# A change to a kernel

A Trainium2 kernel in Tile for eight cores. Each change is traced through the code before it is run; then its result is given, and at the end why.

## The inputs

From the reference program:

~~~python
kernel_name = 'mk_perceiver_d1_seqx_r2_588161'
~~~

The reference program's inputs, by name, type and shape, before any split over the cores:

~~~text
x: bfloat16 [1, 512, 512]
ctx_1024: bfloat16 [1, 8192, 512]
L0_xattn_Wq: bfloat16 [512, 512]
L0_xattn_bq: bfloat16 [512]
L0_xattn_Wk: bfloat16 [512, 512]
L0_xattn_bk: bfloat16 [512]
L0_xattn_Wv: bfloat16 [512, 512]
L0_xattn_bv: bfloat16 [512]
L0_xattn_Wo: bfloat16 [512, 512]
L0_xattn_bo: bfloat16 [512]
L0_attn_w_qkv: bfloat16 [512, 1536]
L0_attn_proj_matrix: bfloat16 [16, 32, 128]
L0_attn_w_out: bfloat16 [512, 512]
L0_attn_b_out: bfloat16 [512]
L0_ffn_W1: bfloat16 [2048, 512]
L0_ffn_b1: bfloat16 [2048]
L0_ffn_W2: bfloat16 [512, 2048]
L0_ffn_b2: bfloat16 [512]
~~~

## The kernel

This version passes the check below. Parts that the changes do not touch are left out, as marked.

~~~python
from concourse import mybir
import concourse.bass as bass
from concourse.masks import make_identity
BF = mybir.dt.bfloat16
F32 = mybir.dt.float32
AF = mybir.ActivationFunctionType
ALU = mybir.AluOpType
AX = mybir.AxisListType
MAGIC = 12582912.0
GROUPS = [list(range(8))]
AXES = ("core_a", "core_b", "hbm")
def input_shard_spec():
    return {
        "x": (None, AXES, None),
        "ctx_1024": (None, AXES, None),
        "L0_attn_proj_matrix": (AXES, None, None),
# ... lines 17 to 19 left out
def kernel(tc, ins, outs):
    nc = tc.nc
    ins = {k: v[:] for k, v in ins.items()}
    x = ins["x"][0]
    ctx = ins["ctx_1024"][0]
# ... lines 25 to 28 left out
    PE, DVE = mybir.EngineType.PE, mybir.EngineType.DVE
    def gather(dst, src, pattern, mode="repeat", stream=None):
        with tc.collective(replica_groups=GROUPS, shared_outs=[dst], sems=1, stream=stream) as cc:
            (recv,) = cc.sems
            inc = cc.remote_dma_broadcast_einops(dst, src, remote_sem=recv, **{mode: pattern})
            cc.wait_inc(recv, inc, acquire=[dst])
    with (
        tc.sbuf_pool(name="const", bufs=1) as cp,
        tc.sbuf_pool(name="work", bufs=1) as wp,
        tc.sbuf_pool(name="small", bufs=3) as sp,
        tc.sbuf_pool(name="probs", bufs=LAG + 2) as pp,
        tc.sbuf_pool(name="xchg", bufs=2) as xp,
        tc.manual_schedule(engines={PE, DVE}),
    ):
        pool = tc.psum_pool(name="ps", bufs=1)
        ps = pool.__enter__()
        rows = lambda t: t.rearrange("(t p) n -> p t n", p=128)
        x_own = cp.tile([64, 512], BF, name="x_own")
        ctx_sb = cp.tile([128, 8, 512], BF, name="ctx_sb", tag="ctx")
        wq = cp.tile([128, 4, 512], BF, name="wq", tag="wq")
        wk = cp.tile([128, 4, 512], BF, name="wk", tag="wk")
        wv = cp.tile([128, 4, 512], BF, name="wv", tag="wv")
        wo = cp.tile([128, 4, 512], BF, name="wo")
        wout = cp.tile([128, 4, 512], BF, name="wout")
        w1 = cp.tile([128, 2, 512], BF, name="w1")
        w2 = cp.tile([128, 4, 256], BF, name="w2")
        wqkv = cp.tile([128, 4, 3, 64], BF, name="wqkv")
        proj = cp.tile([128, 128], BF, name="proj")
        brow = cp.tile([24, 128], BF, name="brow")
        bq_r = cp.tile([1, 512], BF, name="bq_r")
        bv_b = cp.tile([128, 512], BF, name="bv_b")
        bo_r = cp.tile([1, 512], BF, name="bo_r")
        bout_r = cp.tile([1, 512], BF, name="bout_r")
        b2b = cp.tile([128, 256], BF, name="b2b")
        dma = nc.sync.dma_start
        dma(out=x_own[:], in_=x)
        dma(out=ctx_sb[:, 0:2, :], in_=rows(ctx[0:256, :]))
        dma(out=wq[:, :, 0:256], in_=rows(ins["L0_xattn_Wq"])[:, :, 0:256])
        dma(out=wk[:, :, 0:256], in_=rows(ins["L0_xattn_Wk"])[:, :, 0:256])
        dma(out=bq_r[:], in_=ins["L0_xattn_bq"].unsqueeze(0))
        for e in range(2):
            dma(out=brow[0:8, 64 * e:64 * e + 64], in_=ins["L0_xattn_bk"].rearrange("(t p) -> t p", p=64))
        dma(out=brow[8:24, :], in_=ins["L0_ffn_b1"].rearrange("(t p) -> t p", p=128))
        for t in range(1, 4):
            dma(out=ctx_sb[:, 2 * t:2 * t + 2, :], in_=rows(ctx[t * 256:(t + 1) * 256, :]))
        pid = nc.sync.partition_id()
        def late_loads(after):
            def dma(**kw):
                d = nc.sync.dma_start(**kw)
                tc.add_manual_dep(d.ins, after.ins.name,
                                  mybir.DependencyInfo(mybir.DependencyClass.Sync, mybir.DependencyReason.DATA),
                                  reason="after the first queries")
            dma(out=wv[:], in_=rows(ins["L0_xattn_Wv"]))
            dma(out=bv_b[:], in_=ins["L0_xattn_bv"].unsqueeze(0).to_broadcast([128, 512]))
            dma(out=wq[:, :, 256:512], in_=rows(ins["L0_xattn_Wq"])[:, :, 256:512])
            dma(out=wk[:, :, 256:512], in_=rows(ins["L0_xattn_Wk"])[:, :, 256:512])
            dma(out=w1[:], in_=rows(ins["L0_ffn_W1"]))
            dma(out=w2[:], in_=rows(ins["L0_ffn_W2"]))
            for k in range(2):
                dma(out=proj[64 * k:64 * k + 64, :], in_=ins["L0_attn_proj_matrix"].rearrange("h d f -> (h d) f"))
            dma(out=wo[:], in_=rows(ins["L0_xattn_Wo"]))
            dma(out=wout[:], in_=rows(ins["L0_attn_w_out"]))
            dma(out=bo_r[:], in_=ins["L0_xattn_bo"].unsqueeze(0))
            dma(out=bout_r[:], in_=ins["L0_attn_b_out"].unsqueeze(0))
            for hf in range(2):
                dma(out=b2b[64 * hf:64 * hf + 64, :],
                    in_=ins["L0_ffn_b2"][hf * 256:(hf + 1) * 256].unsqueeze(0).to_broadcast([64, 256]))
            for k in range(3):
                dma(out=wqkv[:, :, k, :], in_=rows(ins["L0_attn_w_qkv"])[:, :, bass.ds(pid * 64 + k * 512, 64)])
        wsrc = cp.tile([128, 512], BF, name="wsrc")
        nc.vector.memset(wsrc[:], 0.0)
        ident = cp.tile([128, 128], BF, name="ident")
        make_identity(nc, ident[:])
        mhalf = cp.tile([128, 1], F32, name="mhalf")
        nc.gpsimd.memset(mhalf[:], -0.5)
        magic = cp.tile([128, 1], F32, name="magic")
        nc.gpsimd.memset(magic[:], MAGIC)
        ones_r = cp.tile([1, 128], BF, name="ones_r")
        nc.gpsimd.memset(ones_r[:], 1.0)
        vt = cp.tile([128, 8, 16, 64], BF, name="vt")
        ones_c = cp.tile([128, 32], BF, name="ones_c")
        nc.gpsimd.memset(ones_c[:], 1.0)
        identf = cp.tile([128, 128], F32, name="identf")
        ident255 = cp.tile([128, 128], F32, name="ident255")
        onesf = cp.tile([128, 128], F32, name="onesf")
        perm = cp.tile([128, 2, 2, 32], BF, name="perm")
        va = cp.tile([128, 4, 2, 33], BF, name="va")
        one32 = cp.tile([128, 128], BF, name="one32")
        neg1 = cp.tile([128, 1], F32, name="neg1")
        nc.gpsimd.memset(neg1[:], -1.0)
        full1 = cp.tile([128, 512], BF, name="full1")
        def late_constants():
            nc.gpsimd.tensor_copy(identf[:], ident[:])
            nc.gpsimd.tensor_scalar(ident255[:], ident[:], 1.0 / 255.0, 0.0, ALU.mult, ALU.add)
            nc.gpsimd.memset(onesf[:], 1.0)
            nc.gpsimd.tensor_copy(perm[:], ident[:].rearrange("p (a n c) -> p n a c", a=2, n=2))
            nc.gpsimd.memset(va[:], 1.0)
            nc.gpsimd.memset(full1[:], 1.0)
            nc.gpsimd.memset(one32[:], 0.0)
            for r in range(4):
                nc.gpsimd.memset(one32[32 * r:32 * r + 1, :], 1.0)
        def bank(shape, dt=F32, name="t"):
            return ps.tile(shape, dt, name=name, tag="s", bufs=3)
        warm_t = {}
        def warm(n, cols=512):
            w = warm_t["w"]
            for _ in range(n):
                nc.tensor.matmul(w[:, 0:cols], wsrc[:, 0:128], wsrc[:, 0:cols], start=True, stop=True)
        def layernorm_stats(src):
            P = src.shape[0]
            mv = sp.tile([P, 2], F32, name="mv")
            st = sp.tile([P, 6], F32, name="st")
            nc.vector.bn_stats(st[:], src)
            nc.vector.bn_aggr(mv[:], st[:])
            ve = sp.tile([P, 1], F32, name="ve")
            nc.vector.tensor_scalar(ve[:], mv[:, 1:2], 1e-5, None, ALU.add)
            rs = sp.tile([P, 1], F32, name="rs")
            nc.gpsimd.tensor_tensor(rs[:], ve[:], mhalf[0:P, :], ALU.pow)
            return mv, rs
        def transpose_rows(dst, src):
            tp = bank([128, 4, 64], BF, "tp")
            for d in range(4):
                nc.tensor.transpose(tp[:, d, :], src[:, d * 128:(d + 1) * 128], ident[0:64, 0:64])
            nc.vector.tensor_copy(dst, tp[:])
        warm_t["w"] = bank([128, 512])
        warm(9)
        mv, rs = layernorm_stats(x_own[:])
        xn = wp.tile([64, 512], BF, name="xn", tag="n1")
        nc.vector.tensor_scalar(xn[:], x_own[:], mv[:, 0:1], rs[:, 0:1], ALU.subtract, ALU.mult)
# ... lines 158 to 165 left out
        def evac(eng, dst, src, bias=None):
            if eng is nc.vector:
                if bias is None:
                    nc.vector.tensor_copy(dst, src)
                else:
                    nc.vector.tensor_scalar(dst, src, bias, None, ALU.add)
            else:
                nc.scalar.activation(dst, src, AF.Identity, bias=0.0 if bias is None else bias)
        def ctx_transpose(t, tp, eng):
            for d in range(4):
                nc.tensor.transpose(tp[:, d, :], ctx_sb[:, t, d * 128:(d + 1) * 128], ident[:])
            evac(eng, ctxT[:, :, t % 2, t // 2, :], tp[:, 0:4, :])
        def q_first():
            p = ps.tile([128, 2, 64], F32, name="pq", tag="pj")
            for pr in range(2):
                for d in range(-1, 4):
                    for e in range(2):
                        o, c = slice(64 * e, 64 * e + 64), slice(64 * pr, 64 * pr + 64)
                        if d < 0:
                            nc.tensor.matmul(p[o, pr, :], bq_r[:, c], ones_r[:, 0:64], start=True, stop=False)
                        else:
                            nc.tensor.matmul(p[o, pr, :], wq[:, d, c], xnT[:, d, :], start=False, stop=d == 3)
            ready = nc.vector.tensor_copy(q_own[:], p[:])
            late_loads(ready)
            gather(qTa[:], q_own[:], "R p g f -> S p g R f")
        bank_of = ["pj"]
        def q_rest():
            p = ps.tile([128, 3, 64], F32, name="pq", tag=bank_of[0])
            for g in range(3):
                for d in range(-1, 4):
                    for e in range(2):
                        o, k = slice(64 * e, 64 * e + 64), 128 * (g + 1) + 64 * e
                        if d < 0:
                            nc.tensor.matmul(p[o, g, :], bq_r[:, k:k + 64], ones_r[:, 0:64], start=True, stop=False)
                        else:
                            nc.tensor.matmul(p[o, g, :], wq[:, d, k:k + 64], xnT[:, d, :], start=False, stop=d == 3)
# ... lines 202 to 204 left out
            gather(qTb[:], q_ownb[:].rearrange("p g k f -> p (g k) f"), "R p g f -> S p g R f")
        def k_proj(pr, k0=0, n=4, tag=None, eng=nc.vector):
            p = ps.tile([128, 512], F32, name="pk", tag=tag or bank_of[0])
            for d in range(4):
                for e in range(2):
                    nc.tensor.matmul(p[64 * e:64 * e + 64, 0:128 * n], wk[:, d, 64 * pr:64 * pr + 64],
# ... lines 211 to 213 left out
        def v_proj(u, hf):
            p = ps.tile([128, 2, 256], F32, name="pv", tag=bank_of[0])
            for t in range(2):
                for d in range(4):
                    for e in range(2):
                        nc.tensor.matmul(p[64 * e:64 * e + 64, t, :], ctxT[:, d, t, u, 64 * e:64 * e + 64],
                                         wv[:, d, 256 * hf:256 * hf + 256], start=d == 0, stop=d == 3)
            bv = bv_b[:, 256 * hf:256 * hf + 256].rearrange("p (h c) -> p h c", h=8)
            nc.vector.tensor_tensor(vt[:, 2 * u:2 * u + 2, 8 * hf:8 * hf + 8, 0:32], p[:].rearrange("p t (h c) -> p t h c", h=8),
                                    bv.unsqueeze(1).to_broadcast([128, 2, 8, 32]), ALU.add)
        zT = cp.tile([128, 4, 64], BF, name="zT")
# ... lines 225 to 228 left out
        def score4(j):
            pr, kp = j // 4, j % 4
            s = [bank([128, 2, 512], name="s") for _ in range(2)]
            q = (qTa[:, pr] if pr < 2 else qTb[:, pr - 2]).rearrange("p r f -> p (r f)")
            for e in range(2):
                for h in range(2):
                    r = 64 * e + 32 * h
                    nc.tensor.matmul(s[e][:, h, :], kT[r:r + 32, pr, kp, :], q[r:r + 32, :], start=True, stop=True)
# ... lines 237 to 239 left out
        nc.tensor.transpose(tb[:], brow[:], ident[0:24, 0:24])
        q_first()
        nc.vector.tensor_copy(bcol[:], tb[:])
        nc.scalar.copy(vt[:, :, :, 32:64], ones_c[:].unsqueeze(1).unsqueeze(1).to_broadcast([128, 8, 16, 32]))
        for t in range(8):
            tag = "s" if t in (0, 1, 3, 6) else "pj" if t == 5 else "acc"
            tp = bank([128, 4, 128], BF, "tp") if tag == "s" else ps.tile([128, 4, 128], BF, name="tp", tag=tag)
            ctx_transpose(t, tp, (nc.vector, nc.scalar)[t % 2])
# ... lines 248 to 253 left out
        wfull = [cp.tile([128, 8, 1024], BF, name=f"w{i}full") for i in (1, 2)]
        wmx = cp.tile([128, 2], F32, name="wmx")
        def diag(dst, idn, col):
            P = col.shape[0]
            nc.vector.tensor_scalar(dst, idn[0:P, 0:P], col, None, ALU.mult)
        wm = wp.tile([128, 2, 2], F32, name="wm")
        wmg = wp.tile([128, 8, 2, 2], F32, name="wmg")
        dgw = wp.tile([128, 2, 128], F32, name="dgw", tag="dg")
        def weight_absmax(i, h):
            w = (w1, w2)[i]
            a = w.shape[1] // 2
            nc.vector.tensor_reduce(wm[:, i, h:h + 1], w[:, a * h:a * h + a, :], AX.XY, ALU.max, apply_absolute_value=True)
            if i and h:
                gather(wmg[:], wm[:], "R p w h -> S p R w h", stream="w")
        def weight_diag():
            nc.vector.tensor_reduce(wmx[:], wmg[:].rearrange("p r w h -> p w r h"), AX.XY, ALU.max)
            for i in range(2):
                diag(dgw[:, i, :], identf, wmx[:, i:i + 1])
        def weight_scales():
            pm = ps.tile([128, 2, 128], F32, name="pm", tag="pj")
            for i in range(2):
                nc.tensor.matmul(pm[:, i, :], onesf[:], dgw[:, i, :], start=True, stop=True)
            m = sp.tile([128, 2], F32, name="wgm")
            nc.vector.tensor_reduce(m[:], pm[:], AX.X, ALU.max)
            nc.vector.tensor_scalar(wscale[:], m[:], 1.0 / 127.0, 1e-8, ALU.mult, ALU.max)
            nc.vector.reciprocal(winv[:], wscale[:])
            for i, w in enumerate((w1, w2)):
                flat = w[:].rearrange("p a b -> p (a b)")
                q0 = wp.tile([128, 1024], F32, name="q0", tag="hs0")
                nc.gpsimd.tensor_scalar(q0[:], flat, winv[:, i:i + 1], MAGIC, ALU.mult, ALU.add)
                nc.gpsimd.tensor_scalar(flat, q0[:], -MAGIC, 1.0, ALU.add, ALU.mult)
        def weight_clip(i):
            flat = (w1, w2)[i][:].rearrange("p a b -> p (a b)")
            nc.vector.tensor_scalar(flat, flat, 127.0, -127.0, ALU.min, ALU.max)
        wT = [wp.tile([128, 4, 256], BF, name="w1T", tag="wt0"), wp.tile([128, 2, 512], BF, name="w2T", tag="wt1")]
        def weight_transpose(i, c):
            w = (w1, w2)[i]
            a = w.shape[1]
            tp = ps.tile([128, a, 128], BF, name="tp", tag="pj")
# ... lines 293 to 300 stand in the diff
            nc.scalar.activation(pt[:], sc_t.pop(i)[:], AF.Exp, scale=SCALE)
            pt_t[i] = pt
        def weigh(i):
            pr, kt = steps[i]
            if kt == 7 and pr >= 5 and f"z{pr - 5}" not in done:
                emit(f"z{pr - 5}")
            if kt == 7 and pr < 6:
                late = 12 if pr < 5 else 8
                work.append((f"z{pr}", 0, 602, now + late, lambda: z_sum(pr)))
                for j in range(2):
                    work.append((f"z{pr}{j}", 0, 604, now + late + 1 + 2 * j, lambda j=j: z_div(pr, j)))
# ... lines 312 to 317 left out
            if kt == 7:
                busy_dve(598)
                snd = xp.tile([128, 8, 64], BF, name="snd", bufs=3)
                (nc.scalar.copy if pr == 7 else nc.vector.tensor_copy)(snd[:].rearrange("p a b -> p (a b)"), acc_t.pop(pr)[:])
                rcv_t[pr] = xp.tile([128, 8, 64], BF, name="rcv", bufs=5)
                gather(rcv_t[pr][:], snd[:], "R p S f -> S p R f", mode="rearrange")
        def z_sum(pr):
            zs_t[pr] = sp.tile([128, 64], F32, name="zs")
            nc.vector.tensor_reduce(zs_t[pr][:], rcv_t.pop(pr)[:].rearrange("p r f -> p f r"), AX.X, ALU.add)
        def z_div(pr, j):
            g, o, zs, r = pr // 2, 64 * (pr % 2), zs_t[pr], slice(64 * j, 64 * j + 32)
            nc.vector.reciprocal(rec[r, pr, :], zs[64 * j + 32:64 * j + 64, :])
            nc.vector.tensor_tensor(zT[o + 32 * j:o + 32 * j + 32, g, :], zs[r, :], rec[r, pr, :], ALU.mult)
        work = [("Q1", 700, 1060, 3, q_rest), ("const", 0, 0, 0, late_constants)]
        for t in range(4):
            work.append((f"V{t}0", 1052, 598, (1, 2, 4, 5)[t], lambda t=t: v_proj(t, 0)))
            work.append((f"V{t}1", 1052, 598, 19 + 3 * t, lambda t=t: v_proj(t, 1)))
        for p in range(1, 8):
            work.append((f"K{p}", 1052, 658, (0, 0, 7, 13, 16, 31, 36, 39)[p], lambda p=p: k_proj(p, 0, 4)))
# ... lines 337 to 339 left out
        for i, n in ((0, 4), (1, 2)):
            for c in range(n):
                work.append((f"wt{i}{c}", 200 * (i + 1), 200 * (i + 1), 32 + 2 * c + 9 * i, lambda i=i, c=c: weight_transpose(i, c)))
        EXP, MM, SW = 904, 263, 109
        pe, mode, nxt, now = 0, "s", 0, 0
# ... lines 345 to 355 left out
        def emit(name):
# ... lines 357 to 361 left out
            done.add(item[0])
            if item[1]:
                spend(item[1], "t" if name[:2] == "wt" else "a", free[bank_of[0]])
# ... lines 365 to 382 left out
        for j in range(32):
# ... lines 384 to 395 left out
            for nm in late:
                if nm not in done:
                    emit(nm)
# ... lines 399 to 411 left out
                elif av:
                    next_weigh()
                else:
                    early = min((w for w in work if w[0][0] in "KV" and w[1]), key=lambda w: w[3], default=None)
                    if early is None or max(pe, free["pj"] if nxt else min(free.values())) + early[1] + SW > limit:
                        break
                    emit(early[0])
        for w in [w for w in work if w[1]]:
            emit(w[0])
        while nxt < 64:
# ... lines 422 to 427 stand in the diff
            tps = tpool.__enter__()
            def bank(shape, dt=F32, name="t", tag="b"):
                return tps.tile(shape, dt, name=name, tag=tag, bufs=5)
            wt = tps.tile([128, 256], F32, name="warm", bufs=1)
            def warm(n):
# ... lines 433 to 448 stand in the diff
                for r in range(8):
                    nc.tensor.matmul(zp[:], perm[:].rearrange("p n a c -> p (n a c)"), rcv[:, r, :], start=r == 0, stop=r == 7)
# ... lines 451 to 626 stand in the diff
            hg = [wp.tile([128, 512], F32, name=f"hg{c}", tag=f"hg{c}") for c in range(2)]
            mh = wp.tile([128, 2, 4], F32, name="mh")
            def hidden(k):
                hp = bank([128, 4, 64], F32, "hp")
                for jj in range(4):
# ... lines 632 to 638 stand in the diff
                                               ALU.mult, ALU.add)
                nc.scalar.activation(hg[k // 2][:, k % 2 * 256:k % 2 * 256 + 256], h.rearrange("p a b -> p (a b)"), AF.Gelu)
            def hidden_range(k):
                g = hg[k // 2][:, k % 2 * 256:k % 2 * 256 + 256]
                nc.vector.tensor_reduce(mh[:, 0, k:k + 1], g, AX.X, ALU.max)
                nc.vector.tensor_reduce(mh[:, 1, k:k + 1], g, AX.X, ALU.min, negate=True)
            hidden(0)
            hidden(1)
            for k in range(2, 4):
                hidden_range(k - 2)
                hidden(k)
            for k in range(2, 4):
# ... lines 651 to 661 stand in the diff
            nc.vector.tensor_scalar(uh[0][:], hg[0][:], sh[:, 1:2], MAGIC, ALU.mult, ALU.add)
            clip_low(m, sh)
            s2 = wp.tile([128, 1], F32, name="s2")
            nc.vector.tensor_tensor(s2[:], sh[:, 0:1], wscale[:, 1:2], ALU.mult)
            hq = [wp.tile([128, 8, 64], BF, name=f"hq{c}", tag=f"wt{c}") for c in range(2)]
            yp = bank([128, 256], F32, "yp")
            for c in range(2):
                flat = hq[c][:].rearrange("p a b -> p (a b)")
                nc.vector.tensor_scalar(flat, uh[c][:], sh[:, 3:4], -MAGIC, ALU.max, ALU.add)
                if c == 0:
                    clip_high(sh)
                nc.vector.tensor_scalar(flat, flat, sh[:, 4:5], None, ALU.min)
                for jj in range(8):
                    j = 8 * c + jj
                    for hf in range(2):
                        o = (j % 2) * 512 + hf * 256
                        nc.tensor.matmul(yp[64 * hf:64 * hf + 64, :], hq[c][:, jj, :], wfull[1][:, j // 2, o:o + 256],
                                         start=j == 0, stop=j == 15)
            y = wp.tile([128, 256], BF, name="y")
            nc.vector.scalar_tensor_tensor(y[:], yp[:], s2[:, 0:1], x2[:], ALU.mult, ALU.add)
            ov = out.rearrange("(r t) (h c) -> h t r c", t=64, h=2)
            yg = cp.tile([128, 8, 256], BF, name="yg", tag="ctx")
            for hf in range(2):
                o = slice(64 * hf, 64 * hf + 64)
                gather(yg[o], y[o, :], "R p f -> S p R f", stream=("w", None)[hf])
# ... lines 687 to 690 left out
        def denominators_range():
            fl = wp.tile([128, 2], F32, name="fl")
            nc.vector.tensor_reduce(fl[:, 0:1], rec[:], AX.XY, ALU.max)
            nc.vector.tensor_reduce(fl[:, 1:2], rec[:], AX.XY, ALU.min, negate=True)
            flg = wp.tile([128, 8, 2], F32, name="flg")
            gather(flg[:], fl[:], "R p f -> S p R f", stream="w")
            return flg
        def denominators_diag(flg):
            fm = wp.tile([128, 2], F32, name="fm")
            nc.vector.tensor_reduce(fm[:], flg[:].rearrange("p r f -> p f r"), AX.X, ALU.max)
            dg = wp.tile([128, 2, 128], F32, name="dgf")
            for i in range(2):
                diag(dg[:, i, :], identf, fm[:, i:i + 1])
            return dg
        def denominators_safe(dg, pm):
            for i in range(2):
                nc.tensor.matmul(pm[:, i, :], onesf[:], dg[:, i, :], start=True, stop=True)
            m = wp.tile([128, 2], F32, name="mf")
            nc.vector.tensor_reduce(m[:], pm[:], AX.X, ALU.max)
# ... lines 710 to 712 left out
            nc.vector.tensor_tensor(ok[:, 2:3], ok[:, 0:1], ok[:, 1:2], ALU.mult)
            oki = wp.tile([128, 1], mybir.dt.int32, name="oki")
            nc.vector.tensor_copy(oki[:], ok[:, 2:3])
            return oki
        def attention_with_max():
# ... lines 718 to 722 left out
            pool = tc.psum_pool(name="psm", bufs=1)
            ps = pool.__enter__()
            def bank(shape, dt=F32, name="t"):
                return ps.tile(shape, dt, name=name, tag="s", bufs=3)
            mloc = wp.tile([128, 4, 16], F32, name="mloc")
            for pr in range(8):
                run = wp.tile([128, 2, 512], F32, name="run", tag="hg0")
                for kt in range(8):
                    s = bank([128, 2, 512], F32, "s")
# ... lines 732 to 736 left out
                for h in range(2):
                    tp = bank([128, 4, 128], F32, "tpm")
                    for b in range(4):
                        nc.tensor.transpose(tp[:, b, :], run[:, h, b * 128:(b + 1) * 128], identf[:])
                    nc.vector.tensor_reduce(mloc[:, :, 2 * pr + h], tp[:], AX.X, ALU.max)
            mall = wp.tile([128, 8, 64], F32, name="mall", tag="hs1")
            gather(mall[:], mloc[:].rearrange("p b h -> p (b h)"), "R p f -> S p R f")
            mx = wp.tile([128, 64], F32, name="mxall")
            nc.vector.tensor_reduce(mx[:], mall[:].rearrange("p r f -> p f r"), AX.X, ALU.max)
            mneg = wp.tile([128, 4, 16], BF, name="mneg")
            nc.vector.tensor_scalar(mneg[:].rearrange("p b h -> p (b h)"), mx[:], -1.0, None, ALU.mult)
            tp = bank([16, 4, 128], BF, "tpn")
            for b in range(4):
                nc.tensor.transpose(tp[:, b, :], mneg[:, b, :], ident[:])
            mrow = wp.tile([128, 512], BF, name="mrow", tag="n1")
            nc.vector.memset(mrow[:], 0.0)
            nc.vector.tensor_copy(mrow[0:16, :], tp[:].rearrange("p b q -> p (b q)"))
            sel = wp.tile([128, 16, 128], BF, name="sel", tag="hg0")
            nc.vector.tensor_copy(sel[:], ident[:, 0:16].unsqueeze(2).to_broadcast([128, 16, 128]))
            for pr in range(8):
                acc = ps.tile([128, 512], F32, name="acc", tag="acc")
                for kt in range(8):
                    s = bank([128, 2, 512], F32, "s")
# ... lines 760 to 763 left out
                    nc.scalar.activation(pt[:], s[:], AF.Exp, scale=SCALE)
# ... lines 765 to 767 left out
                snd = xp.tile([128, 8, 64], BF, name="snd", bufs=3)
                nc.vector.tensor_copy(snd[:].rearrange("p a b -> p (a b)"), acc[:])
                rcv_t[pr] = xp.tile([128, 8, 64], BF, name="rcv", bufs=5)
# ... lines 771 to 776 left out
        oki = tail(True)
# ... lines 778 to 781 left out
~~~

## The check

Each version is built for the chip and then run in the instruction-level simulator with its race detector on. The run must end, and the outputs must be finite and agree with the reference within bounds. A version can fail by a data race, a semaphore race, a deadlock, NaN or inf, wrong values, a read of memory that it has not written, or a refusal by the build. The simulator fills memory that was never written with NaN and refuses most reads of bytes that still belong to an earlier tile. Tile gives a tile its slot at its first write; tiles of one tag take their slots in the order in which the code first writes them, while other ready work may be reordered; a deadlock over slots is found when the kernel is built.

## Change 1, to the kernel above

~~~diff
--- before.py
+++ after.py
@@ -293,8 +293,11 @@
             for t in range(a):
                 nc.tensor.transpose(tp[:, t, :], w[:, t, c * 128:(c + 1) * 128], ident[:])
             nc.vector.tensor_copy(wT[i][:, c, :], tp[:].rearrange("p a b -> p (a b)"))
+            if (i, c) in ((0, 1), (0, 3), (1, 0)):
+                weight_gather(i, c - 1 + i, c + 1)
+        def weight_gather(i, a, b):
             n = wT[i].shape[2]
-            gather(wfull[i][:, :, c * n:(c + 1) * n], wT[i][:, c, :], "R p f -> S p R f", stream="w")
+            gather(wfull[i][:, :, a * n:b * n], wT[i][:, a:b, :].rearrange("p c f -> p (c f)"), "R p f -> S p R f", stream="w")
         done = set()
         def probs(i):
             pt = pp.tile([128, 2, 512], BF, name="pt")
@@ -422,6 +425,7 @@
             next_weigh()
         for w in list(work):
             emit(w[0])
+        weight_gather(1, 1, 2)
         pool.__exit__(None, None, None)
         def tail(check):
             tpool = tc.psum_pool(name="tail", bufs=5)
@@ -433,16 +437,24 @@
                 for _ in range(n):
                     nc.tensor.matmul(wt[:], wsrc[:, 0:128], wsrc[:, 0:256], start=True, stop=True)
             def gate(t):
-                nc.tensor.matmul(wt[:, 0:2], identf[0:64, :], t, start=True, stop=True)
-            def transpose_rows(dst, halves):
-                tp = bank([128, 4, 64], BF, "tp")
-                for d in range(4):
-                    nc.tensor.transpose(tp[:, d, :], halves[d // 2][:, (d % 2) * 128:(d % 2) * 128 + 128], ident[0:64, 0:64])
-                nc.vector.tensor_copy(dst, tp[:])
-            xr = [tps.tile([64, 256], F32, name=f"xr{c}", bufs=1) for c in range(2)]
-            def xacc(lhsT, rhs, start=False, stop=False):
-                for c in range(2):
-                    nc.tensor.matmul(xr[c][:], lhsT, rhs[:, 256 * c:256 * c + 256], start=start, stop=stop, skip_group_check=True)
+                nc.tensor.matmul(wt[:, 0:2], identf[:], t, start=True, stop=True)
+            def transpose_folded(dst, src):
+                tp = bank([128, 2, 128], BF, "tp")
+                for b in range(2):
+                    nc.tensor.transpose(tp[:, b, :], src[:, b * 128:(b + 1) * 128], ident[:])
+                nc.vector.tensor_copy(dst.rearrange("p b a t -> p b (a t)"), tp[:])
+            xd = tps.tile([128, 512], F32, name="xd", bufs=1)
+            xf = tps.tile([128, 256], F32, name="xf", bufs=1)
+            def xwhole(lhsT, rhs, start=False, stop=False):
+                for h in range(2):
+                    nc.tensor.matmul(xd[64 * h:64 * h + 64, :], lhsT, rhs, start=start, stop=stop, skip_group_check=True)
+            def xfold(lhsT, rhs, start=False, stop=False):
+                for h in range(2):
+                    nc.tensor.matmul(xf[64 * h:64 * h + 64, :], lhsT, rhs[:, 256 * h:256 * h + 256], start=start, stop=stop,
+                                     skip_group_check=True)
+            def xacc(lhsT, rhs, start=False):
+                xwhole(lhsT, rhs, start)
+                xfold(lhsT, rhs, start)
             def z_sum_pe(pr):
                 g, o, rcv = pr // 2, 64 * (pr % 2), rcv_t.pop(pr)
                 zp = bank([128, 64], F32, "zp")
@@ -451,176 +463,172 @@
                 nc.vector.reciprocal(rec[0:64, pr, :], zp[64:128, :])
                 nc.vector.tensor_tensor(zT[o:o + 64, g, :], zp[0:64, :], rec[0:64, pr, :], ALU.mult)
             def stats():
-                mv = sp.tile([64, 2], F32, name="mv2")
-                st = sp.tile([64, 2, 6], F32, name="st2")
-                for c in range(2):
-                    nc.vector.bn_stats(st[:, c, :], xr[c][:])
+                mv = sp.tile([128, 2], F32, name="mv2")
+                st = sp.tile([128, 6], F32, name="st2")
+                nc.vector.bn_stats(st[:], xd[:])
                 nc.vector.bn_aggr(mv[:], st[:])
-                ve = sp.tile([64, 1], F32, name="ve")
+                ve = sp.tile([128, 1], F32, name="ve")
                 nc.vector.tensor_scalar(ve[:], mv[:, 1:2], 1e-5, None, ALU.add)
-                rs = sp.tile([64, 1], F32, name="rs")
-                nc.gpsimd.tensor_tensor(rs[:], ve[:], mhalf[0:64, :], ALU.pow)
+                rs = sp.tile([128, 1], F32, name="rs")
+                nc.gpsimd.tensor_tensor(rs[:], ve[:], mhalf[:], ALU.pow)
                 return mv, rs
             def shift(mv, rs):
-                nb = sp.tile([64, 1], F32, name="nb")
+                nb = sp.tile([128, 1], F32, name="nb")
                 nc.vector.tensor_scalar(nb[:], mv[:, 0:1], rs[:, 0:1], -1.0, ALU.mult, ALU.mult)
                 return nb
             z_sum_pe(6)
-            xacc(ident[0:64, 0:64], x_own, start=True)
-            xacc(ones_r[:, 0:64], bo_r)
+            xacc(ident[0:64, 0:64], x_own[:], start=True)
+            xacc(ones_r[:, 0:64], bo_r[:])
             for g in range(3):
                 xacc(zT[:, g, :], wo[:, g, :])
             z_sum_pe(7)
-            xacc(zT[:, 3, :], wo[:, 3, :], stop=True)
+            xwhole(zT[:, 3, :], wo[:, 3, :], stop=True)
+            xfold(zT[:, 3, :], wo[:, 3, :])
             warm(12)
             mv, rs = stats()
-            xn2 = [wp.tile([64, 256], BF, name=f"xn2{c}") for c in range(2)]
             nb = shift(mv, rs)
-            nc.vector.tensor_scalar(xn2[0][:], xr[0][:], mv[:, 0:1], rs[:, 0:1], ALU.subtract, ALU.mult)
-            nc.scalar.activation(xn2[1][:], xr[1][:], AF.Identity, bias=nb[:, 0:1], scale=rs[:, 0:1])
-            xs = wp.tile([128, 4, 64], BF, name="xs")
-            transpose_rows(xs[:], xn2)
-            xg = cp.tile([128, 4, 8, 64], BF, name="xg", tag="wq")
-            gather(xg[:], xs[:], "R p d t -> S p d R t")
+            xs = wp.tile([128, 2, 2, 64], BF, name="xs")
+            xg = [cp.tile([128, 2, 8, 64], BF, name=f"xg{b}", tag=("wq", "wk")[b]) for b in range(2)]
+            xn2 = [wp.tile([128, 128], BF, name=f"xn2{b}") for b in range(2)]
+            nc.vector.tensor_scalar(xn2[0][:], xf[:, 0:128], mv[:, 0:1], rs[:, 0:1], ALU.subtract, ALU.mult)
+            nc.scalar.activation(xn2[1][:], xf[:, 128:256], AF.Identity, bias=nb[:, 0:1], scale=rs[:, 0:1])
+            for b in range(2):
+                tp = bank([128, 128], BF, "tp")
+                nc.tensor.transpose(tp[:], xn2[b][:], ident[:])
+                nc.vector.tensor_copy(xs[:, b, :, :].rearrange("p a t -> p (a t)"), tp[:])
+                gather(xg[b][:], xs[:, b, :, :], "R p a t -> S p a R t", stream=(None, "w")[b])
             warm(11)
             if check:
                 flg = denominators_range()
-            xgf = xg[:].rearrange("p d r t -> p d (r t)")
+            parts = [(b, a) for b in range(2) for a in range(2)]
             def plus_one(dst, r):
-                nc.tensor.matmul(dst[:], one32[r:r + 32, :], full1[r:r + 32, :], start=True, stop=False, skip_group_check=True)
-            kp = [bank([128, 512], F32, f"kp{h}") for h in range(2)]
-            for h in range(2):
-                plus_one(kp[h], 64 + 32 * h)
+                nc.tensor.matmul(dst[:].rearrange("p h f -> p (h f)"), one32[r:r + 32, :], full1[r:r + 32, :], start=True, stop=False, skip_group_check=True)
+            kp = [bank([128, 2, 256], F32, f"kp{c}") for c in range(2)]
+            for c in range(2):
+                plus_one(kp[c], 64 + 32 * c)
             qk = [wp.tile([128, 256], BF, name=f"qk{c}") for c in range(2)]
             pqk = [bank([128, 256], F32, "pqk") for c in range(2)]
+            for b, a in parts:
+                for c in range(2):
+                    nc.tensor.matmul(pqk[c][:], wqkv[:, 2 * a + b, 0:2, :].rearrange("p k c -> p (k c)"),
+                                     xg[b][:, a, 4 * c:4 * c + 4, :], start=(b, a) == (0, 0), stop=(b, a) == (1, 1),
+                                     skip_group_check=True)
             for c in range(2):
-                for d in range(4):
-                    nc.tensor.matmul(pqk[c][:], wqkv[:, d, 0:2, :].rearrange("p k c -> p (k c)"),
-                                     xgf[:, d, 256 * c:256 * c + 256], start=d == 0, stop=d == 3)
-            nc.vector.tensor_copy(qk[0][:], pqk[0][:])
-            nc.scalar.copy(qk[1][:], pqk[1][:])
-            for t in range(4):
-                for h in range(2):
-                    r = 64 + 32 * h
-                    nc.tensor.matmul(kp[h][:, t * 128:(t + 1) * 128], qk[t // 2][r:r + 32, t % 2 * 128:t % 2 * 128 + 128],
-                                     proj[r:r + 32, :], start=False, stop=True, skip_group_check=True)
-            qp = [bank([128, 512], F32, f"qp{h}") for h in range(2)]
-            for h in range(2):
-                plus_one(qp[h], 32 * h)
-            for c in range(2):
-                for h in range(2):
-                    nc.tensor.matmul(qp[h][:, 256 * c:256 * c + 256], proj[32 * h:32 * h + 32, :], qk[c][32 * h:32 * h + 32, :],
-                                     start=False, stop=True, skip_group_check=True)
+                nc.vector.tensor_copy(qk[c][:], pqk[c][:])
             pv = bank([128, 4, 64], F32, "pv2")
             for t in range(4):
-                for d in range(4):
-                    nc.tensor.matmul(pv[:, t, :], xgf[:, d, t * 128:(t + 1) * 128], wqkv[:, d, 2, :], start=d == 0, stop=d == 3)
+                for b, a in parts:
+                    nc.tensor.matmul(pv[:, t, :], xg[b][:, a, 2 * t:2 * t + 2, :].rearrange("p r t -> p (r t)"), wqkv[:, 2 * a + b, 2, :],
+                                     start=(b, a) == (0, 0), stop=(b, a) == (1, 1))
+            for c in range(2):
+                for t in range(2):
+                    for h in range(2):
+                        r = 64 + 32 * h
+                        nc.tensor.matmul(kp[c][:, h, t * 128:(t + 1) * 128], qk[c][r:r + 32, t * 128:t * 128 + 128],
+                                         proj[r:r + 32, :], start=False, stop=True, skip_group_check=True)
+            qp = [bank([128, 2, 256], F32, f"qp{c}") for c in range(2)]
+            for c in range(2):
+                plus_one(qp[c], 32 * c)
+                for h in range(2):
+                    nc.tensor.matmul(qp[c][:, h, :], proj[32 * h:32 * h + 32, :], qk[c][32 * h:32 * h + 32, :],
+                                     start=False, stop=True, skip_group_check=True)
             warm(8)
-            kf = cp.tile([128, 2, 512], BF, name="kf", tag="wk")
-            qf = cp.tile([128, 2, 512], BF, name="qf", tag="wv")
+            kf = cp.tile([128, 2, 2, 256], BF, name="kf", tag="wv")
+            qf = wp.tile([128, 2, 2, 256], BF, name="qf", tag="hg0")
             def elu1(dst, src):
                 e = sp.tile([128, 512], BF, name="e")
                 nc.scalar.activation(e[:], src, AF.Exp, bias=neg1[:])
                 nc.vector.scalar_tensor_tensor(dst, src, 1.0, e[:], ALU.max, ALU.min)
-            for h in range(2):
-                elu1(kf[:, h, :], kp[h][:])
-                if h == 0:
-                    nc.vector.tensor_copy(va[:, :, :, 0:32], pv[:].rearrange("p t (h c) -> p t h c", h=2))
-            for h in range(2):
-                elu1(qf[:, h, :], qp[h][:])
+            flat = lambda t: t.rearrange("p h f -> p (h f)")
+            nc.vector.tensor_copy(va[:, :, :, 0:32], pv[:].rearrange("p t (h c) -> p t h c", h=2))
+            for c in range(2):
+                elu1(flat(kf[:, c]), flat(kp[c][:]))
+            for c in range(2):
+                elu1(flat(qf[:, c]), flat(qp[c][:]))
             kvp = bank([128, 2, 33], F32, "kvp")
             for h in range(2):
                 for t in range(4):
-                    nc.tensor.matmul(kvp[:, h, :], kf[:, h, t * 128:(t + 1) * 128], va[:, t, h, :], start=t == 0, stop=t == 3)
+                    nc.tensor.matmul(kvp[:, h, :], kf[:, t // 2, h, t % 2 * 128:t % 2 * 128 + 128], va[:, t, h, :], start=t == 0, stop=t == 3)
             kv = wp.tile([128, 2, 33], BF, name="kv")
             nc.scalar.copy(kv[:], kvp[:])
             warm(2)
             asd = wp.tile([64, 8, 64], BF, name="asd", tag="n3")
             at, ad, ar = [], [], []
-            for h in range(2):
-                at.append(bank([64, 8, 33], F32, "at"))
-                for r in range(8):
-                    nc.tensor.matmul(at[h][:, r, :], qf[:, h, r * 64:(r + 1) * 64], kv[:, h, :], start=True, stop=True)
-                ad.append(sp.tile([64, 8], F32, name="ad"))
-                nc.vector.tensor_scalar(ad[h][:], at[h][:, :, 32], 1e-8, None, ALU.add)
-            for h in range(2):
-                ar.append(sp.tile([64, 8], F32, name="ar"))
-                nc.vector.reciprocal(ar[h][:], ad[h][:])
-            for h in range(2):
-                nc.vector.tensor_tensor(asd[:, :, 32 * h:32 * h + 32], at[h][:, :, 0:32],
-                                        ar[h][:].unsqueeze(2).to_broadcast([64, 8, 32]), ALU.mult)
+            for c in range(2):
+                at.append(bank([64, 4, 2, 33], F32, "at"))
+                for r in range(4):
+                    for h in range(2):
+                        nc.tensor.matmul(at[c][:, r, h, :], qf[:, c, h, r * 64:(r + 1) * 64], kv[:, h, :], start=True, stop=True)
+                ad.append(sp.tile([64, 4, 2], F32, name="ad"))
+                nc.vector.tensor_scalar(ad[c][:], at[c][:, :, :, 32], 1e-8, None, ALU.add)
+                ar.append(sp.tile([64, 4, 2], F32, name="ar"))
+                nc.vector.reciprocal(ar[c][:], ad[c][:])
+                nc.vector.tensor_tensor(asd[:, 4 * c:4 * c + 4, :].rearrange("p r (h f) -> p r h f", h=2), at[c][:, :, :, 0:32],
+                                        ar[c][:].unsqueeze(3).to_broadcast([64, 4, 2, 32]), ALU.mult)
             arv = wp.tile([64, 8, 64], BF, name="arv")
             gather(arv[:], asd[:], "R p S f -> S p R f", mode="rearrange")
-            xacc(ones_r[:, 0:64], bout_r)
+            xacc(ones_r[:, 0:64], bout_r[:])
             warm(10)
             aT = wp.tile([128, 4, 64], BF, name="aT")
-            arvf = arv[:].rearrange("p r f -> p (r f)")
-            transpose_rows(aT[:], [arvf[:, 0:256], arvf[:, 256:512]])
+            tp = bank([128, 4, 64], BF, "tp")
             for d in range(4):
-                xacc(aT[:, d, :], wout[:, d, :], stop=d == 3)
+                nc.tensor.transpose(tp[:, d, :], arv[:].rearrange("p r f -> p (r f)")[:, d * 128:d * 128 + 128], ident[0:64, 0:64])
+            nc.vector.tensor_copy(aT[:], tp[:])
+            for f in (xwhole, xfold):
+                for d in range(4):
+                    f(aT[:, d, :], wout[:, d, :], stop=d == 3)
             warm(16)
             mv, rs = stats()
-            mr = wp.tile([64, 2, 2], F32, name="mr")
-            for c in range(2):
-                nc.vector.tensor_reduce(mr[:, 0, c:c + 1], xr[c][:], AX.X, ALU.max)
-                nc.vector.tensor_reduce(mr[:, 1, c:c + 1], xr[c][:], AX.X, ALU.min, negate=True)
-            mr2 = wp.tile([64, 2], F32, name="mr2")
-            nc.vector.tensor_reduce(mr2[:], mr[:], AX.X, ALU.max)
-            mm = wp.tile([64, 2], F32, name="mmx")
-            nc.vector.tensor_scalar(mm[:, 0:1], mr2[:, 0:1], mv[:, 0:1], rs[:, 0:1], ALU.subtract, ALU.mult)
-            nc.vector.tensor_scalar(mm[:, 1:2], mr2[:, 1:2], mv[:, 0:1], rs[:, 0:1], ALU.add, ALU.mult)
+            mr = wp.tile([128, 2], F32, name="mr")
+            nc.vector.tensor_reduce(mr[:, 0:1], xf[:], AX.X, ALU.max)
+            nc.vector.tensor_reduce(mr[:, 1:2], xf[:], AX.X, ALU.min, negate=True)
+            mm = wp.tile([128, 2], F32, name="mmx")
+            nc.vector.tensor_scalar(mm[:, 0:1], mr[:, 0:1], mv[:, 0:1], rs[:, 0:1], ALU.subtract, ALU.mult)
+            nc.vector.tensor_scalar(mm[:, 1:2], mr[:, 1:2], mv[:, 0:1], rs[:, 0:1], ALU.add, ALU.mult)
             nb = shift(mv, rs)
-            def scale_gather(mm, P, nm):
-                mg = wp.tile([P, 8, 2], F32, name="mg" + nm)
+            def scale_gather(mm, nm):
+                mg = wp.tile([128, 8, 2], F32, name="mg" + nm)
                 gather(mg[:], mm, "R p f -> S p R f")
                 return mg
-            def scales(mg, P, nm):
-                mx = wp.tile([P, 2], F32, name="mx" + nm)
+            def scales(mg, nm):
+                mx = wp.tile([128, 2], F32, name="mx" + nm)
                 nc.vector.tensor_reduce(mx[:], mg[:].rearrange("p r f -> p f r"), AX.X, ALU.max)
-                dg = wp.tile([P, 2, 128], F32, name="dg" + nm, tag="dg")
                 pm = bank([128, 2, 128], F32, "pm")
                 for i in range(2):
-                    diag(dg[:, i, 0:P], ident255, mx[:, i:i + 1])
-                    nc.tensor.matmul(pm[:, i, 0:P], onesf[0:P, :], dg[:, i, 0:P], start=True, stop=True)
+                    nc.tensor.matmul(pm[:, i, :], mx[:, i:i + 1].to_broadcast([128, 128]), ident255[:], start=True, stop=True)
                 m = wp.tile([128, 2], F32, name="m" + nm)
-                nc.vector.tensor_reduce(m[:], pm[:, :, 0:P], AX.X, ALU.max)
+                nc.vector.tensor_reduce(m[:], pm[:], AX.X, ALU.max)
                 sc = wp.tile([128, 5], F32, name="sc" + nm)
                 nc.vector.tensor_scalar(sc[:, 0:1], m[:, 0:1], m[:, 1:2], 1e-8, ALU.add, ALU.max)
                 nc.vector.reciprocal(sc[:, 1:2], sc[:, 0:1])
-                nc.vector.tensor_scalar(sc[:, 2:3], sc[:, 1:2], -255.0, None, ALU.mult)
                 return m, sc
             def clip_low(m, sc):
+                nc.vector.tensor_scalar(sc[:, 2:3], sc[:, 1:2], -255.0, None, ALU.mult)
                 nc.vector.tensor_scalar(sc[:, 3:4], m[:, 1:2], sc[:, 2:3], MAGIC, ALU.mult, ALU.add)
                 nc.vector.tensor_scalar(sc[:, 3:4], sc[:, 3:4], MAGIC - 255.0, MAGIC, ALU.max, ALU.min)
             def clip_high(sc):
                 nc.vector.tensor_scalar(sc[:, 4:5], sc[:, 3:4], 255.0 - MAGIC, None, ALU.add)
-            gate(mr2[:])
+            gate(mr[:])
             warm(10)
-            mg = scale_gather(mm[:], 64, "x")
-            xn3 = [wp.tile([64, 256], F32, name=f"xn3{c}") for c in range(2)]
-            for c in range(2):
-                nc.scalar.activation(xn3[c][:], xr[c][:], AF.Identity, bias=nb[:, 0:1], scale=rs[:, 0:1])
+            mg = scale_gather(mm[:], "x")
+            xn3 = wp.tile([128, 256], F32, name="xn3")
+            nc.scalar.activation(xn3[:], xf[:], AF.Identity, bias=nb[:, 0:1], scale=rs[:, 0:1])
             x2 = wp.tile([128, 256], F32, name="x2")
-            for c in range(2):
-                nc.scalar.copy(x2[64 * c:64 * c + 64, :], xr[c][:])
+            nc.scalar.copy(x2[:], xf[:])
             nc.gpsimd.tensor_tensor(x2[:], x2[:], b2b[:], ALU.add)
-            m, sx = scales(mg, 64, "x")
+            m, sx = scales(mg, "x")
             warm(13)
-            u = [wp.tile([64, 256], F32, name=f"ux{c}") for c in range(2)]
-            nc.scalar.activation(u[1][:], xn3[1][:], AF.Identity, bias=magic[0:64, :], scale=sx[0:64, 1:2])
-            nc.vector.tensor_scalar(u[0][:], xn3[0][:], sx[0:64, 1:2], MAGIC, ALU.mult, ALU.add)
+            u = wp.tile([128, 256], F32, name="ux")
+            nc.vector.tensor_scalar(u[:], xn3[:], sx[:, 1:2], MAGIC, ALU.mult, ALU.add)
             clip_low(m, sx)
             s1 = wp.tile([128, 1], F32, name="s1")
             nc.vector.tensor_tensor(s1[:], sx[:, 0:1], wscale[:, 0:1], ALU.mult)
-            xq = [wp.tile([64, 256], BF, name=f"xq{c}") for c in range(2)]
-            for c in range(2):
-                nc.vector.tensor_scalar(xq[c][:], u[c][:], sx[0:64, 3:4], -MAGIC, ALU.max, ALU.add)
-                if c == 0:
-                    clip_high(sx)
-            for c in range(2):
-                nc.vector.tensor_scalar(xq[c][:], xq[c][:], sx[0:64, 4:5], None, ALU.min)
-            xqT = wp.tile([128, 4, 64], BF, name="xqT")
-            transpose_rows(xqT[:], xq)
+            xq = wp.tile([128, 256], BF, name="xq")
+            nc.vector.tensor_scalar(xq[:], u[:], sx[:, 3:4], -MAGIC, ALU.max, ALU.add)
+            clip_high(sx)
+            nc.vector.tensor_scalar(xq[:], xq[:], sx[:, 4:5], None, ALU.min)
+            xqT = wp.tile([128, 2, 2, 64], BF, name="xqT")
+            transpose_folded(xqT[:], xq[:])
             if check:
                 flags_diag = denominators_diag(flg)
             hs = [wp.tile([128, 8, 64], F32, name=f"hs{c}", tag=f"hs{c}") for c in range(2)]
@@ -632,7 +640,7 @@
                     j = 4 * k + jj
                     for d in range(4):
                         o = d * 256 + (j % 2) * 128
-                        nc.tensor.matmul(hp[:, jj, :], wfull[0][:, j // 2, o:o + 128], xqT[:, d, :], start=d == 0, stop=d == 3)
+                        nc.tensor.matmul(hp[:, jj, :], wfull[0][:, j // 2, o:o + 128], xqT[:, d % 2, d // 2, :], start=d == 0, stop=d == 3)
                 h = hs[k // 2][:, k % 2 * 4:k % 2 * 4 + 4, :]
                 nc.vector.scalar_tensor_tensor(h, hp[:], s1[:, 0:1],
                                                bcol[:, 8 + 4 * k:12 + 4 * k].unsqueeze(2).to_broadcast([128, 4, 64]),
@@ -651,11 +659,11 @@
                 hidden_range(k)
             mh2 = wp.tile([128, 2], F32, name="mh2")
             nc.vector.tensor_reduce(mh2[:], mh[:], AX.X, ALU.max)
-            mg = scale_gather(mh2[:], 128, "h")
+            mg = scale_gather(mh2[:], "h")
             if check:
                 oki = denominators_safe(flags_diag, bank([128, 2, 128], F32, "pmf"))
             warm(12)
-            m, sh = scales(mg, 128, "h")
+            m, sh = scales(mg, "h")
             warm(10)
             uh = [wp.tile([128, 512], F32, name=f"uh{c}", tag=f"hs{c}") for c in range(2)]
             nc.scalar.activation(uh[1][:], hg[1][:], AF.Identity, bias=magic[:], scale=sh[:, 1:2])
~~~

### Trace

1. The diff in order, without judgement.
 - `weight_transpose` now gathers in groups through the new `weight_gather(i, a, b)`; it touches `wT`, `wfull` and stream "w". One last `weight_gather(1, 1, 2)` stands before `pool.__exit__`.
 - `gate` takes 128 rows; the tail's `transpose_rows` becomes `transpose_folded`.
 - PSUM tiles `xr0`, `xr1` become `xd` [128,512] and `xf` [128,256]; `xacc` is split into `xwhole` and `xfold`.
 - `stats` and `shift` run on 128 rows. `xg` becomes two tiles under tags "wq" and "wk", with gathers on streams None and "w".
 - `kp`, `qp` are split by token half `c` instead of head `h`. `kf` moves to tag "wv" and `qf` to `wp` tag "hg0".
 - `at` is split by token half; `asd` is written by halves.
 - `scales` drops `dg` and feeds a broadcast `mx` to the PE; `u`, `xq`, `xn3` are folded; `hidden` indexes `xqT[:, d % 2, d // 2, :]`.

2. Weight gathers. The calls made are (0,1) -> `weight_gather(0, 0, 2)`, (0,3) -> `(0, 2, 4)`, (1,0) -> `(1, 0, 1)`, then `(1, 1, 2)`. Columns for i=0 are 0:512 and 512:1024 with n=256; for i=1 they are 0:512 and 512:1024 with n=512. All 1024 columns of both `wfull` tiles are covered. Could (0,1) be emitted before (0,0)? The due times are 32+2c, ascending, but the picking lines of the scheduler are left out. The final call follows `for w in list(work): emit(w[0])`, so `wT[1][:, 1]` is written by then.

3. PSUM space in the tail: tag "b" has 5 banks, `warm` 1, `xd` 1 (512 x 4 = 2048 B), `xf` 1, total 8. That fits the eight banks.

4. Accumulation in `xd` and `xf`. `start=True` for h=0 writes partitions 0-63 and for h=1 writes 64-127. By the Trainium skill's PSUM page a first matmul clears bits only in the quadrants it writes, so the halves do not disturb each other. `xfold(zT[:, 3, :], wo[:, 3, :])` leaves out `stop` before `xf` is read. The same page says that on hardware the stop flag has no observable effect and that a synchronised mid-group read is allowed. The later `bout_r` matmuls add because the bits stay set. The values hold.

5. DVE and ACT now read one bank: `xf[:, 0:128]` on DVE and `xf[:, 128:256]` on ACT, where `xr[0]`, `xr[1]` were two banks. Is this a collision? Tile orders any same-bank pair of two engines within a tensor, so the two reads are serialised; the cost is time.

6. Folded layout. `xn2[b]` row 64a+t, column j, holds feature 256a+128b+j, which is chunk 2a+b. After the transpose, `xs[:, b, a, t]` and `xg[b][:, a, R, t]` carry that chunk, and `wqkv[:, 2 * a + b, ...]` matches. For `xqT` the same mapping gives b = d % 2, a = d // 2, as `hidden` uses. `b2b` is already folded as rows 64·hf. These indices agree.

7. Tags. `xg` needs 2·8·64·2 = 2048 B in slots of 4096 B; `kf` needs 2048 B in "wv"; `qf` needs 2048 B in "hg0", whose `hg0` is 512·4 = 2048 B. `qf` is last read by the `at` matmuls, well before `hidden(0)` writes `hg[0]`. No cycle appears.

8. Rotation of tag "b": zp, zp, tp, tp, kp0, kp1, pqk0, pqk1, pv, qp0, qp1. With five slots, `qp0` waits at worst for `kp0`, released by the first `elu1` on `kf`. On DVE that follows the `qk` copies and the `va` copy, none of which needs `qp`. On PE the `kp` matmuls stand before `plus_one(qp[c], ...)`. No deadlock.

9. `scales`: `mx[:, i:i+1].to_broadcast([128, 128])` as the stationary operand gives out[m, n] = mx[n]/255, and a max over n is the intended scale. The operand is fp32 in SBUF with a step of 0 on the free dimension, dim 0 still stepping rows. `ident255` is written by `late_constants`. The result equals the former diagonal product up to rounding.

10. Row tiles in `kp`. Formerly `plus_one(kp[h], 64 + 32 * h)` and the feature matmuls used the same r = 64 + 32h per bank, so each bank saw one row tile. Now, for c=0:
 - `plus_one(kp[0], 64)`: K=32 at rows 64-95, writing all 512 columns.
 - t=0, h=0: r=64, writing `kp[0][:, 0, 0:128]`.
 - t=0, h=1: r=96, writing `kp[0][:, 1, 0:128]`.
 - t=1 repeats 64, then 96. For c=1, t=1 the last pair is again 64 and 96.
 `kp[c]` is 2·256·4 = 2048 B, one bank, and every output covers all four quadrants. Do rows 64 and 96 run at once? Both operands start at those partitions (`qk[c][r:r + 32, ...]`, `proj[r:r + 32, :]`), so the row tiles differ.

11. Does anything order these two writes? They are adjacent matmuls on PE with disjoint columns and no data dependency. `tc.manual_schedule(engines={PE, DVE})` fixes issue order only. Tile gives two TensorE instructions queue order, which is not enough across row tiles of one tiling mode that write one bank quadrant; giving each row tile its own PSUM tile avoids that. The Trainium skill, on TensorE, says matmuls in distinct row groups run concurrently, starts about 4 ns apart. Completion in program order does not stop the overlap, since N=128 streaming lasts far longer than 4 ns. The Trainium skill on PSUM says that different row tiles may not access one bank at the same time, that software must prevent it, and that it raises PSUM_COLLISION at four or more fp32 columns. Here there are 128 columns. Disjoint columns do not help. This does not close.

12. `qp` has the same form: `qp[c][:, h, :]` takes h=0 from rows 0-31 and h=1 from rows 32-63, into one bank, 256 columns each. In addition `plus_one(qp[1], 32)` is followed by a row-0 matmul into that bank.

13. Contrast with `score4`, which also uses four row tiles: `s[e][:, h, :]` has 512 fp32 per h, so each h has its own bank. The remaining matmuls, `kvp` and `at`, contract over 128 rows, so no row tiles meet there.

14. Weighing. Layout, space, slots and the new scales hold. The fault met first is in `kp`, where row tiles 64 and 96 write one bank back to back with nothing between; `qp` repeats it. It follows from issue order and does not depend on data. The forecast is a PSUM bank conflict between two TensorE writes, reported as a data race. What remains uncertain is whether the detector follows row tiles.

Verdict before the run: it fails with a data race (chance of passing: 20 in 100).

### Result

The version failed with a data race.

~~~text
concourse.bass_interp.WorkerRaceCondition: Worker process crashed during simulation: 1 (exit code 1), 2 (exit code 1), 3 (exit code 1), 4 (exit code 1), 5 (exit code 1), 6 (exit code 1), 8 (exit code 1)
Worker 1 raised bass_rust.PsumBankConflict: PSUM bank conflict (core 0): PE WRITE(kp0_1330) and the earlier PE WRITE(kp0_1330) both use PSUM bank 6, partitions 0-31, and nothing orders them: the earlier instruction is PE instruction #1322 and engine PE is only synchronized with PE instructions through #1286. PSUM collision: two Tensor Engine matmuls from different row tiles (stationary operands at SBUF partitions 64 and 96, tiling mode 32x128) write the same PSUM bank quadrant (partitions 0-127 and 0-127) without ordering. The PE array runs different row tiles of one tiling mode concurrently;  [cut]
Prior Instruction I-1365 :  PE Matmult out=[dt.float32@kp0_1330_set:[[512, 128], [1, 128]]] in=[dt.bfloat16@proj_124_set+8192:[[128, 32], [1, 128]], dt.bfloat16@qk0_1334_set+16384:[[256, 32], [1, 128]]] start_tensor_calc=False stop_tensor_calc=True tile_size=(32, 128) tile_position=(64, 0) ldweights=False  layer=timed_kernel
Current Instruction I-1366 :  PE Matmult out=[dt.float32@kp0_1330_set+256:[[512, 128], [1, 128]]] in=[dt.bfloat16@proj_124_set+12288:[[128, 32], [1, 128]], dt.bfloat16@qk0_1334_set+24576:[[256, 32], [1, 128]]] start_tensor_calc=False stop_tensor_calc=True tile_size=(32, 128) tile_position=(96, 0) ldweights=False  layer=timed_kernel
Prior Instruction Traceback:
File "kernel.py", line 785, in kernel
oki = tail(True)
File "kernel.py", line 527, in tail
nc.tensor.matmul(kp[c][:, h, t * 128:(t + 1) * 128], qk[c][r:r + 32, t * 128:t * 128 + 128],
~~~

## Trying a fix

Steps 10 and 11 found this. The message's operands at partitions 64 and 96 are `proj`/`qk0` rows for h=0 and h=1; instructions I-1365 and I-1366 write `kp0` at columns 0 and 256, bank 6. Step 12's `qp` has the same slip and is mended too.

~~~diff
--- before.py
+++ after.py
@@ -504,7 +504,7 @@
             def plus_one(dst, r):
                 nc.tensor.matmul(dst[:].rearrange("p h f -> p (h f)"), one32[r:r + 32, :], full1[r:r + 32, :], start=True, stop=False, skip_group_check=True)
-            kp = [bank([128, 2, 256], F32, f"kp{c}") for c in range(2)]
-            for c in range(2):
-                plus_one(kp[c], 64 + 32 * c)
+            kp = [bank([128, 2, 256], F32, f"kp{h}") for h in range(2)]
+            for h in range(2):
+                plus_one(kp[h], 64 + 32 * h)
             qk = [wp.tile([128, 256], BF, name=f"qk{c}") for c in range(2)]
             pqk = [bank([128, 256], F32, "pqk") for c in range(2)]
@@ -525,11 +525,12 @@
                     for h in range(2):
                         r = 64 + 32 * h
-                        nc.tensor.matmul(kp[c][:, h, t * 128:(t + 1) * 128], qk[c][r:r + 32, t * 128:t * 128 + 128],
+                        nc.tensor.matmul(kp[h][:, c, t * 128:(t + 1) * 128], qk[c][r:r + 32, t * 128:t * 128 + 128],
                                          proj[r:r + 32, :], start=False, stop=True, skip_group_check=True)
-            qp = [bank([128, 2, 256], F32, f"qp{c}") for c in range(2)]
+            qp = [bank([128, 2, 256], F32, f"qp{h}") for h in range(2)]
+            for h in range(2):
+                plus_one(qp[h], 32 * h)
             for c in range(2):
-                plus_one(qp[c], 32 * c)
                 for h in range(2):
-                    nc.tensor.matmul(qp[c][:, h, :], proj[32 * h:32 * h + 32, :], qk[c][32 * h:32 * h + 32, :],
+                    nc.tensor.matmul(qp[h][:, c, :], proj[32 * h:32 * h + 32, :], qk[c][32 * h:32 * h + 32, :],
                                      start=False, stop=True, skip_group_check=True)
             warm(8)
@@ -537,13 +538,14 @@
             qf = wp.tile([128, 2, 2, 256], BF, name="qf", tag="hg0")
             def elu1(dst, src):
-                e = sp.tile([128, 512], BF, name="e")
+                e = sp.tile([128, 256], BF, name="e")
                 nc.scalar.activation(e[:], src, AF.Exp, bias=neg1[:])
                 nc.vector.scalar_tensor_tensor(dst, src, 1.0, e[:], ALU.max, ALU.min)
-            flat = lambda t: t.rearrange("p h f -> p (h f)")
             nc.vector.tensor_copy(va[:, :, :, 0:32], pv[:].rearrange("p t (h c) -> p t h c", h=2))
             for c in range(2):
-                elu1(flat(kf[:, c]), flat(kp[c][:]))
+                for h in range(2):
+                    elu1(kf[:, c, h, :], kp[h][:, c, :])
             for c in range(2):
-                elu1(flat(qf[:, c]), flat(qp[c][:]))
+                for h in range(2):
+                    elu1(qf[:, c, h, :], qp[h][:, c, :])
             kvp = bank([128, 2, 33], F32, "kvp")
             for h in range(2):
~~~

Each `kp[h]` bank now sees only row tile 64 + 32h, and each `qp[h]` bank only row tile 32h, seeds included. The `kf` and `qf` layouts by token half stay, so later reads need no change. Eight `elu1` calls of 256 columns rotate through `e`; tag "b" still needs five banks, and no `kp` reader waits for `qp`. The remaining risk is a later fault in the parts the stopped run never reached, such as the broadcast operand in `scales`. Chance of passing: 77 in 100.

The patched version passed the check.

The run passed, so the message's conflict is gone. The patch cures the fault: each `kp[h]` and `qp[h]` bank has one row tile. No run tested the `qp` hunk alone, and the patched version was not run on a chip. It gives up the PSUM tile per token half: one tile holds both halves, so Tile's same-bank ordering puts the `c=0` reads after the `c=1` matmuls. The layouts of `kf` and `qf` by token half stay.

## Why change 1 failed

The deciding rule is in the message and in the Trainium skill's PSUM page: different row tiles of one tiling mode must not write one bank quadrant at once, and software must order them. Before the change each `kp[h]` and `qp[h]` had a bank of its own and took one row tile. A chip would likely be harmed: the skill measured error 1004 for such writes at four or more fp32 columns; here there are 128.

The trace in hindsight. The forecast was right. Steps 10 and 11 decided it. The result settles step 14's doubt "whether the detector follows row tiles": it does.

Step 13 is false in "The remaining matmuls, `kvp` and `at`, contract over 128 rows, so no row tiles meet there": they are not all the remaining ones. The `ones_r` bias matmuls contract 1 row, and those with `ident[0:64, 0:64]` contract 64. All of them start at row 0 and the patched version keeps them, so only the list was wrong, not the finding that no fault lies there.

Step 12's second site, `qp` from rows 0 and 32, is removed in the patched version by `qp[h][:, c, :]`, with the seed `plus_one(qp[h], 32 * h)` on the same row tile. Step 2 left the emission order on left-out scheduler lines.

To carry over. When a change regroups matmuls with a contraction under 128 rows, list for each PSUM bank the SBUF start partitions of the operands that write it; two different row tiles of one tiling mode need separate banks or quadrants, or an ordering that PE queue order does not give, even on disjoint columns.
